# A change to a kernel

A Trainium2 kernel in raw Bass. Each change is traced through the code before it is run; then its result is given, and at the end why.

## The inputs

From the reference program:

~~~python
kernel_name = 'mk_lm_tower_d1_tok_ids2048_r4_e46c6d'
~~~

The reference program's inputs, by name, type and shape:

~~~text
x: int32 [16, 256]
L0_tok_emb_table: float32 [128, 512]
L0_tok_norm_weight: float32 [512]
L0_tok_proj_weight: float32 [512, 512]
L0_attn_Wq: float32 [512, 512]
L0_attn_Wk: float32 [512, 512]
L0_attn_Wv: float32 [512, 512]
L0_attn_Wo: float32 [512, 512]
L0_attn_gamma: float32 [32]
L0_attn_beta: float32 [32]
L0_ffn_SU_ug: float32 [512]
L0_ffn_SU_dp: float32 [2048]
L0_ffn_Wscale_ug: float32 [4096]
L0_ffn_Wscale_dp: float32 [512]
L0_ffn_W_up: float32 [2048, 512]
L0_ffn_W_gate: float32 [2048, 512]
L0_ffn_W_down: float32 [512, 2048]
~~~

## The kernel

This version passes the check below. Parts that the changes do not touch are left out, as marked.

~~~python
from contextlib import ExitStack
import concourse.bass as bass
from concourse import mybir
ALU = mybir.AluOpType
ACT = mybir.ActivationFunctionType
AX = mybir.AxisListType
F32 = mybir.dt.float32
F16 = mybir.dt.float16
I32 = mybir.dt.int32
U32 = mybir.dt.uint32
P = 128
SLOTS = 32
# ... lines 13 to 24 left out
NORM_BESIDE, SCALE_BESIDE = 2, 3
DIAG_BESIDE = {3: (6,), 5: (7,)}
BOUND_BESIDE, FIT_BESIDE = 4, 5
DOWN_ORDER = (3, 2, 0, 1)
MIXED_BEFORE = 2
MIX_BESIDE = (1, 2, 3, 4, 5, 6, 7, 8, 9, 10, 11, 12, 12, 13)
SUMS_AT = (4, 8, 12, 15)
ROWS_AT = (17, 19, 21, 23)
# ... lines 33 to 38 stand in the diff
def down_turns(p):
    return [p - UNITS_BESIDE] if UNITS_BESIDE <= p < UNITS_BESIDE + 16 else []
def down_evicts(p):
# ... lines 42 to 47 stand in the diff
    BATCH, SEQ = x.shape
    DH = gamma.shape[0]
    H = D // DH
    INTER = w_up.shape[0]
    DC = D // P
    FT = INTER // P
    T = 512
    NB = BATCH * SEQ // T
    QUADS = H // 4
    GROUPS = 2 * INTER // 512
    UNITS = GROUPS * DC
    D_UNITS = FT
    PARAMS = 8 * 16
    assert VOCAB == P and SEQ == 256 and D == 512 and DH == 32 and FT == 16 and T == 2 * SEQ
    x_rows = x.rearrange("(n s) t -> n (s t)", s=2)
    x_cols = x.rearrange("(n s) (c p) -> n p (s c)", s=2, p=P)
    out_rows = out.rearrange("(n s) (c p) d -> n (s c) p d", s=2, p=P)
    def rows(v, n):
        return v.rearrange("(a n) -> a n", a=1).broadcast_to([P, n])
    def in_rows(v):
        return v.rearrange("(c p) -> c p", p=P)
    ctx = ExitStack()
    with ctx:
        def sb(name, shape, dt=F32):
            return ctx.enter_context(nc.sbuf_tensor(name, shape, dt))
# ... lines 73 to 78 stand in the diff
        val = sb("val", [P, 2, H, DH + 1], F16)
        wo_t = sb("wo_t", [P, 2, DC, D], F16)
        c16 = sb("c16", [P, 640], F16)
        ident16, cum0, cum1 = c16[:, 0:128], c16[:, 128:384], c16[:, 384:512]
        iota_row = c16[:, 512:640]
        hada16 = sb("hada16", [P, P], F16)
        su_b = sb("su_b", [P, D])
        ccol = sb("ccol", [P, 3])
        eps_col, iota_col = ccol[:, 0:2], ccol[:, 2:3]
        hid = sb("hid", [P, 2, FT, T], F16)
        xT = sb("xT", [P, 2, DC, T], F16)
        h1 = sb("h1", [P, 2, 4, D])
        oT = sb("oT", [P, QUADS, 2, T], F16)
        prod = sb("prod", [P, 2, T])
# ... lines 93 to 102 stand in the diff
        sg = sb("sg", [P, T])
        x16 = sg[:, :].bitcast(F16).rearrange("p (l d) -> p l d", l=2)
        a32 = sb("a32", [P, T])
        h_row = sb("h_row", [P, D])
        o_out = [a32, a32, a32, h_row]
        o16 = h_row[:, :].bitcast(F16).rearrange("p (l d) -> p l d", l=2)
        zr = sb("zr", [P, 4, 4])
        bn = sb("bn", [P, 6])
        mv = sb("mv", [P, 2])
        ve = sb("ve", [P, 4])
        rstd = sb("rstd", [P, 4])
        mhalf = sb("mhalf", [P, 64])
        pc = sb("pc", [P, 52])
        su_d, ws_u, ws_g, ws_d = pc[:, 0:FT], pc[:, FT:2 * FT], pc[:, 2 * FT:3 * FT], pc[:, 3 * FT:3 * FT + DC]
        sc = sb("sc", [P, 2 * FT])
        kap = sb("kap", [P, FT])
        vn = sb("vn", [P, 16])
        gl = sb("gl", [P, 16])
# ... lines 121 to 123 left out
        HID = [words(hid[:, i // 2, 8 * (i % 2):8 * (i % 2) + 8, :].rearrange("p a b -> p (a b)")) for i in range(4)]
        GU = [words(wgu[:, n, :, :, :].rearrange("p a b c -> p (a b c)")) for n in range(GROUPS)]
        WD = [words(wd[:, i, :, :, :, :].rearrange("p q a b c -> p (q a b c)")) for i in range(DC)]
        OT, XT = [words(t[:, :, :, :].rearrange("p a b c -> p (a b c)")) for t in (oT, xT)]
        P16 = words(p16[:, :, :, :].rearrange("p a b c -> p (a b c)"))
# ... lines 129 to 136 left out
        raw = [v.rearrange("p (k i d) -> p k i d", k=DC, d=P) for v in GU]
        gb, stat = cnt[:, 0:64], cnt[:, 64:192]
# ... lines 139 to 147 left out
        banks = [ctx.enter_context(nc.psum_tensor(f"bank{i}", [P, 512], F32)) for i in range(8)]
        GATE, UP = banks[0:2], banks[2:4]
        Y = banks[0:4]
        PICK = banks[4:6]
        COUNT = banks[7]
        HEADS = [banks[6 + i][:, 0:8 * (DH + 1)].rearrange("p (i d) -> p i d", d=DH + 1) for i in range(2)]
        WOUT = banks[6:8]
# ... lines 155 to 158 left out
        VT, PROJ, QKV, QK_TURN, SCORE = banks[6], banks[7], [banks[7], banks[6], banks[1]], banks[4:6], banks[4:8]
        names = """c_land e_land nw_land p_land w_land0 w_land1 w_land2 w_land3 par_land h_stored
        gu_land0 gu_land1 gu_land2 gu_land3 gu_land4 gu_land5 gu_land6 gu_land7 d_land0 d_land1 d_land2 d_land3
        ids_land idc_land hrow_land stored
        dve_step pool_step
        emb_ss emb_n t_ready t_copied vt_ready vt_copied proj_ready tok_ready x1_ready qk_ready v_ready
        prm_ready prm_copied hada16_ready
        feat_ready score_ready a_sq a_hi a_lo v_hi v_lo wo_hi wo_lo wo_scale wo_sum
        wv_sq wv_ss wv_diag wo_sq pow_asked pow_given qk_turned qk_copied
# ... lines 168 to 173 stand in the diff
        xc_done xhada_ready xThi_done xT_done
        gate_ready up_ready silu_done a_done ah_done al_done y_ready y_done y_last_done""".split()
        S = {n: sem(n) for n in names}
        def column(n):
            return 4 * (n // 2) + FT * (n % 2)
        def pair_columns(v, g):
            return v[:, :].rearrange("p (w c) -> p w c", w=2)[:, :, 4 * g:4 * g + 4]
# ... lines 181 to 183 left out
        def _(sp):
# ... lines 185 to 192 left out
            def gu_load(n):
                w, g = (w_up if n % 2 else w_gate), n // 2
                for i in range(4):
                    rows_of_tile = w[512 * g + P * i:512 * g + P * i + P, :].rearrange("p (k d) -> p k d", k=DC)
                    nc.sync.dma_start(raw[n][:, :, i, :], rows_of_tile).then_inc(S[f"gu_land{n}"], 16)
# ... lines 198 to 201 left out
            nc.sync.dma_start(ids_b[:, :], x_rows[0:1, :].broadcast_to([P, T])).then_inc(S["ids_land"], 16)
            nc.sync.dma_start(ids_c[:, :], x_cols[0, :, :]).then_inc(S["idc_land"], 16)
            small_load(2)
            gu_load(0)
            gu_load(1)
            small_load(3)
            down_load(3)
            for n in range(2, GROUPS):
                gu_load(n)
            down_load(2)
            sp.wait_ge(S["qk_ready"], 1)
# ... lines 213 to 222 stand in the diff
                nc.sync.dma_start(ids_c[:, :], x_cols[n, :, :]).then_inc(S["idc_land"], 16)
            def o_turn(n, q):
                if n and q == 0:
                    sp.wait_ge(S["wo_ready"], 4 * n)
                sp.wait_ge(S["ol_done"], QUADS * n + q + 1)
                nc.sync.dma_start_transpose(oT[:, q, :, :].rearrange("p l (m t) -> p (l m) t", t=P),
                                            o16.rearrange("p l d -> p (l d)")).then_inc(S["oT_done"], 16)
            def x_turn(n, m):
                sp.wait_ge(S["xl_done"], 4 * n + m + 1)
                if n or m:
                    sp.wait_ge(S["xhada_ready"], 4 * n + m)
                nc.sync.dma_start_transpose(xn16.rearrange("p (k t) -> p k t", t=P),
                                            x16.rearrange("p l d -> p (l d)")).then_inc(S["xc_done"], 16)
# ... lines 236 to 247 stand in the diff
                    if m < 3:
                        sp.wait_ge(S["y_done"], 3 * b + m + 1)
                    else:
                        sp.wait_ge(S["y_last_done"], b + 1)
                    nc.sync.dma_start(out_rows[b, m, :, :], o_out[m][:, :])\
# ... lines 253 to 262 stand in the diff
                block_io(b, b + 2 if b + 2 < NB else None, b + 1 if b + 1 < NB else None)
            sp.wait_ge(S["stored"], 16 * 4 * NB)
            sp.wait_ge(S["h_stored"], 16)
        @block.gpsimd
        def _(pool):
            steps = [0]
            def link(ins):
# ... lines 270 to 286 left out
            power(vn[:, 4:8], vn[:, 0:4]).then_inc(S["wv_diag"], 1)
            for i in range(2):
                pool.wait_ge(S["pow_asked"], 4 + i)
                power(stat[:, 96 + 16 * i:112 + 16 * i], stat[:, 64 + 16 * i:80 + 16 * i]).then_inc(S["pow_given"], 1)
            pair_power(0)
            pool.wait_ge(S["wo_scale"], 2)
            power(red[:, 3:4], red[:, 2:3]).then_inc(S["wo_scale"], 1)
# ... lines 294 to 301 stand in the diff
                pool.wait_ge(S["h_stored"], 16)
                pool.wait_ge(S["idc_land"], 16)
                pool.wait_ge(S["score_ready"], 1)
                for m in range(4):
                    nc.gpsimd.indirect_dma_start(h1[:, 0, m, :], None, h_table,
                                                 bass.IndirectOffsetOnAxis(ids_c[:, m:m + 1].bitcast(U32), axis=0))\
                        .then_inc(S["hrow_land"], 16)
            first_rows()
            def attend(n, s):
                if s in SUMS_AT:
                    q = SUMS_AT.index(s)
                    pool.wait_ge(S["oh_done"], QUADS * n + q + 1)
                    nc.gpsimd.tensor_tensor(o16[:, 1, :], wide[:, :], o16[:, 0, :], ALU.subtract)\
                        .then_inc(S["ol_done"], 1)
                if s in ROWS_AT and not first(n):
                    m = ROWS_AT.index(s)
                    pool.wait_ge(S["h_stored"], 16)
                    pool.wait_ge(S["wo_ready"], 4 * n + 1)
                    pool.wait_ge(S["h1_done"], 4 * n + m)
                    nc.gpsimd.indirect_dma_start(h_row[:, :], None, h_table,
                                                 bass.IndirectOffsetOnAxis(ids_c[:, m:m + 1].bitcast(U32), axis=0))\
                        .then_inc(S["hrow_land"], 16)
                if s in WO_AT:
                    m = WO_AT.index(s)
                    pool.wait_ge(S["ve_done"], 4 * n + m + 1)
                    power(rstd[:, m:m + 1], ve[:, m:m + 1]).then_inc(S["rstd_done"], 1)
            def feed(b, s):
                if s < FT:
                    pool.wait_ge(S["ah_done"], FT * b + s + 1)
                    nc.gpsimd.tensor_tensor(hid[:, 1, s, :], a32[:, :], hid[:, 0, s, :], ALU.subtract)\
# ... lines 332 to 337 stand in the diff
                if s == BOUND_AT + 2:
                    bound_power(0)
            def pair(b, s):
                if s:
                    product(b + 1, s)
# ... lines 343 to 352 stand in the diff
                if s == BOUND_BESIDE + 1:
# ... lines 354 to 360 stand in the diff
                feed(NB - 1, s)
        @block.vector
        def _(dve):
            steps = [0]
            def link(ins):
                steps[0] += 1
                ins.then_inc(S["dve_step"], 1)
                dve.wait_ge(S["dve_step"], steps[0])
            def power_of_two(dst, src):
                return nc.vector.tensor_scalar(dst.bitcast(U32), src.bitcast(U32), EXPONENT, None, ALU.bitwise_and)
            def butterfly(t, v):
                nc.vector.tensor_tensor(t[:, :, 0, :], v[:, :, 0, :], v[:, :, 1, :], ALU.add)
                return nc.vector.tensor_tensor(t[:, :, 1, :], v[:, :, 0, :], v[:, :, 1, :], ALU.subtract)
# ... lines 374 to 383 left out
            def group_diag(n):
# ... lines 385 to 387 left out
                elif n == 1:
                    dve.wait_ge(S["t_ready"], 16)
                nc.vector.tensor_tensor(gu_diags[n], ident.rearrange("p (a b) -> p a b", a=1).broadcast_to([P, 4, P]),
                                        rn[:, c].rearrange("p (a b) -> p a b", b=1).broadcast_to([P, 4, P]), ALU.mult)\
                    .then_inc(S["gu_diag"], 1)
            def unit(u, bank):
                dve.wait_ge(S["w_hi"], u + 1)
                nc.vector.tensor_tensor(wgu[:, u // 4, u % 4, 1, :], bank[:, :], wgu[:, u // 4, u % 4, 0, :],
                                        ALU.subtract).then_inc(S["w_lo"], 1)
            def down_mix(k):
# ... lines 398 to 402 left out
                elif k > MIXED_BEFORE and k % 4 == 0:
# ... lines 404 to 407 left out
                link(nc.vector.tensor_tensor(v[:, :, 1, :], v[:, :, 0, :], v[:, :, 1, :], ALU.subtract))
                nc.vector.scalar_tensor_tensor(v[:, :, 0, :], v[:, :, 0, :], 2.0, v[:, :, 1, :], ALU.mult, ALU.subtract)\
                    .then_inc(S["d_mix"], 1)
            def down_unit(v):
# ... lines 412 to 414 left out
                nc.vector.scalar_tensor_tensor(w[:, 1, :], D_HADA[:, :], s_w[:, half:half + 1], w[:, 0, :],
                                               ALU.mult, ALU.subtract).then_inc(S["d_lo"], 1)
# ... lines 417 to 420 left out
            def half_terms(i):
                c, cu = slice(8 * i, 8 * i + 8), slice(FT + 8 * i, FT + 8 * i + 8)
# ... lines 423 to 432 left out
            def half_scale(i):
                dve.wait_ge(S["bound_pow"], i + 1)
                c, cu = slice(8 * i, 8 * i + 8), slice(FT + 8 * i, FT + 8 * i + 8)
# ... lines 436 to 450 left out
                link(nc.vector.tensor_scalar(s_w, s_w, 2.0 ** 9, None, ALU.mult))
                link(nc.vector.tensor_tensor(gl[:, 12:13], gl[:, 12:13], gl[:, 8:9], ALU.mult))
                link(nc.vector.reciprocal(gl[:, 15:16], gl[:, 12:13]))
                nc.vector.tensor_scalar(k_d, gl[:, 15:16], 2.0 ** -24 / INTER ** 0.5, None, ALU.mult).then_inc(S["bound_done"], 1)
            def down_scale():
                dve.wait_ge(S["turned"], UNITS)
                for i in range(4):
# ... lines 458 to 474 stand in the diff
            link(nc.vector.memset(ones, 1.0))
            nc.vector.memset(val[:, 0, :, DH:DH + 1], 1.0)
            nc.vector.memset(val[:, 1, :, DH:DH + 1], 0.0).then_inc(S["v_lo"], 1)
            dve.wait_ge(S["emb_ss"], 1)
            nc.vector.tensor_scalar(stat[:, 0:1], stat[:, 10:11], 1.0 / D, 1e-6, ALU.mult, ALU.add).then_inc(S["pow_asked"], 1)
            dve.wait_ge(S["nw_land"], 16)
            dve.wait_ge(S["pow_given"], 1)
# ... lines 482 to 485 left out
            nc.vector.tensor_scalar(stat[:, 2:3], stat[:, 11:12], 1.0 / D, 1e-6, ALU.mult, ALU.add).then_inc(S["pow_asked"], 1)
# ... lines 487 to 491 left out
            nc.vector.tensor_scalar(stat[:, 4:5], mv[:, 1:2], 1e-5, None, ALU.add).then_inc(S["pow_asked"], 1)
            dve.wait_ge(S["pow_given"], 3)
            nc.vector.tensor_scalar(x1, h_tok, mv[:, 0:1], stat[:, 5:6], ALU.subtract, ALU.mult).then_inc(S["x1_ready"], 1)
# ... lines 495 to 498 left out
            def heads(v, n=H):
                return v.rearrange("p (h d) -> p h d", d=DH)
            def wide_row(v):
                return v.rearrange("p (a d) -> p a d", a=1).broadcast_to([P, H, DH])
            def per_head(v):
                return v.rearrange("p (h a) -> p h a", a=1).broadcast_to([P, H, DH])
            def features(i):
# ... lines 506 to 509 left out
                link(nc.vector.tensor_tensor(heads(b), heads(a), wide_row(gb[:, 32:64]), ALU.add))
                link(nc.vector.reduce_sum(mean, heads(b), AX.X))
                link(nc.vector.tensor_scalar(mean, mean, 1.0 / DH, None, ALU.mult))
                link(nc.vector.tensor_tensor(heads(a), heads(b), per_head(mean), ALU.subtract))
                link(nc.vector.tensor_tensor(b, a, a, ALU.mult))
                link(nc.vector.reduce_sum(var, heads(b), AX.X))
                nc.vector.tensor_scalar(var, var, 1.0 / DH, 1e-5, ALU.mult, ALU.add).then_inc(S["pow_asked"], 1)
# ... lines 517 to 526 left out
            for rt in range(DC):
                last = nc.vector.tensor_scalar(v_diag[:, rt, :], ident, vn[:, 4 + rt:5 + rt], None, ALU.mult)
            last.then_inc(S["wv_diag"], 1)
# ... lines 530 to 538 left out
            att_v = att[:, :, :, :].rearrange("p l (q j) v -> p l j q v", j=4)
            for j in range(4):
                dve.wait_ge(S["a_hi"], j + 1)
                nc.vector.scalar_tensor_tensor(att_v[:, 1, j, :, :], sq[:, j, :].rearrange("p (q v) -> p q v", v=P), 32.0,
                                               att_v[:, 0, j, :, :], ALU.mult, ALU.subtract).then_inc(S["a_lo"], 1)
            dve.wait_ge(S["v_hi"], 1)
            nc.vector.scalar_tensor_tensor(val[:, 1, :, 0:DH], heads(QKV[2][:, :]), V_TOP, val[:, 0, :, 0:DH],
                                           ALU.mult, ALU.subtract).then_inc(S["v_lo"], 1)
# ... lines 547 to 552 left out
                link(power_of_two(gl[:, 2:3], red[:, 3:4]))
                link(nc.vector.tensor_scalar(vn[:, 0:4], vn[:, 8:12], gl[:, 2:3], 2.0 ** 15, ALU.mult, ALU.mult))
                link(nc.vector.reciprocal(gl[:, 4:5], gl[:, 2:3]))
                nc.vector.tensor_scalar(k_o, gl[:, 4:5], 2.0 ** -15 / V_TOP, None, ALU.mult).then_inc(S["wo_scale"], 1)
            def wo_low(k):
                dve.wait_ge(S["wo_hi"], k + 1)
                nc.vector.scalar_tensor_tensor(wo_t[:, 1, k, :], TURN_SMALL[16 + k][:, :], vn[:, k:k + 1], wo_t[:, 0, k, :],
                                               ALU.mult, ALU.subtract).then_inc(S["wo_lo"], 1)
# ... lines 561 to 573 stand in the diff
                    dve.wait_ge(S["heads_ready"], i + 1)
                    for k in range(2):
                        z = HEADS[k][:, :, DH:DH + 1].rearrange("p (m h) a -> p m (h a)", m=2)
                        last = nc.vector.tensor_tensor(zr[:, 2 * k:2 * k + 2, :], z,
                                                       eps_col.rearrange("p (m a) -> p m a", a=1).broadcast_to([P, 2, 4]),
                                                       ALU.add)
                    last.then_inc(S["den_done"], 1)
# ... lines 581 to 584 left out
                    for k in range(2):
                        last = nc.vector.tensor_tensor(
                            wide[:, 256 * k:256 * k + 256].rearrange("p (i d) -> p i d", d=DH), HEADS[k][:, :, 0:DH],
                            zr[:, 2 * k:2 * k + 2, :].rearrange("p m (h a) -> p (m h) a", a=1).broadcast_to([P, 8, DH]),
                            ALU.mult)
                    last.then_inc(S["o_done"], 1)
                if s in X_LOW_AT:
                    m = X_LOW_AT.index(s)
                    i = 4 * n + m
                    dve.wait_ge(S["xh_done"], i + 1)
                    nc.vector.scalar_tensor_tensor(x16[:, 1, :], wide[:, :], rstd[:, m:m + 1], x16[:, 0, :],
                                                   ALU.mult, ALU.subtract).then_inc(S["xl_done"], 1)
                if s in X_MIX_AT:
                    m = X_MIX_AT.index(s)
# ... lines 599 to 601 left out
                    nc.vector.tensor_tensor(xT[:, 1, :, c], PICK[1][:, :].rearrange("p (k t) -> p k t", t=P), xT[:, 0, :, c],
                                            ALU.subtract).then_inc(S["xT_done"], 1)
                if s in WO_AT:
                    m = WO_AT.index(s)
                    i = 4 * n + m
                    dve.wait_ge(S["wo_ready"], i + 1)
                    dve.wait_ge(S["hrow_land"], 64 if isinstance(n, int) and n == 0 else 16 * (i + 1))
                    row = h1[:, n % 2, m, :] if isinstance(n, int) else h1[:, bass.ds(n % 2, 1), m, :].rearrange("p a d -> p (a d)")
                    resid = row if isinstance(n, int) and n == 0 else h_row[:, :]
                    nc.vector.scalar_tensor_tensor(row, WOUT[m % 2][:, :], k_o, resid, ALU.mult, ALU.add)\
# ... lines 612 to 619 left out
                    nc.vector.tensor_scalar(ve[:, m:m + 1], mv[:, 1:2], 1e-5, None, ALU.add).then_inc(S["ve_done"], 1)
                    dve.wait_ge(S["xl_done"], i)
                    dve.wait_ge(S["ol_done"], QUADS * n + QUADS)
                    nc.vector.scalar_tensor_tensor(wide[:, :], row, mv[:, 0:1], su_b[:, :], ALU.subtract, ALU.mult)\
# ... lines 624 to 628 left out
            def feed(b, s, bank):
                if s < FT:
                    i = FT * b + s
# ... lines 632 to 637 left out
            def finish(b, m):
                i = 4 * b + m
                dve.wait_ge(S["y_ready"], i + 1)
                if m:
                    dve.wait_ge(S["stored"], 16 * i)
                nc.vector.scalar_tensor_tensor(o_out[m][:, :], Y[m][:, :], k_d,
                                               h1[:, bass.ds(b % 2, 1), m, :].rearrange("p a d -> p (a d)"),
                                               ALU.mult, ALU.add).then_inc(S["y_done" if m < 3 else "y_last_done"], 1)
# ... lines 646 to 711 left out
            with dve.Fori(1, NB - 1) as b:
# ... lines 713 to 724 left out
            for s in range(SLOTS):
                feed(NB - 1, s, UP[s % 2])
            for m in range(4):
                finish(NB - 1, m)
        @block.scalar
        def _(act):
            squares = {}
            def square_sum(dst, src, name, unused=sg[:, :], **kw):
                if squares:
                    act.wait_ge(S[squares["last"]], squares[squares["last"]])
                squares[name] = squares.get(name, 0) + 1
                squares["last"] = name
                out = unused if len(src.shape) == 2 else unused.rearrange("p (k d) -> p k d", d=src.shape[2])
                nc.scalar.activation(out, src, ACT.Square, accum_out=dst, **kw).then_inc(S[name], 1)
            def copy(dst, src, **kw):
                return nc.scalar.activation(dst, src, ACT.Copy, **kw)
            def gu_square(n, i):
# ... lines 742 to 745 left out
                square_sum(ss[:, column(n) + i:column(n) + i + 1], raw[n][:, :, i, :], "gu_ss",
# ... lines 747 to 755 left out
            def unit(u, bank):
                act.wait_ge(S["turned"], u + 1)
                copy(wgu[:, u // 4, u % 4, 0, :], bank[:, :]).then_inc(S["w_hi"], 1)
# ... lines 759 to 765 left out
            def small_copy(u):
                act.wait_ge(S["t_ready"], u + 1)
                copy(small_t[u // 4][:, u % 4, :], TURN_SMALL[u][:, :]).then_inc(S["t_copied"], 1)
            act.wait_ge(S["vt_ready"], 1)
            copy(xTf, VT[:, :]).then_inc(S["vt_copied"], 1)
# ... lines 771 to 777 left out
            nc.scalar.dma_start(h_table, h_tok).then_inc(S["h_stored"], 16)
            act.wait_ge(S["vt_ready"], 2)
            copy(xTf, VT[:, :]).then_inc(S["vt_copied"], 1)
# ... lines 781 to 788 left out
            def qk_copy(i):
                act.wait_ge(S["qk_turned"], i + 1)
                copy(qkT[:, 512 * i:512 * i + 512], QK_TURN[i][:, :]).then_inc(S["qk_copied"], 1)
# ... lines 792 to 799 left out
            act.wait_ge(S["h_stored"], 16)
            act.wait_ge(S["score_ready"], 1)
            att_v = att[:, :, :, :].rearrange("p l (q j) v -> p l j q v", j=4)
            for j in range(4):
                nc.scalar.activation(sq[:, j, :], SCORE[j][:, :], ACT.Square).then_inc(S["a_sq"], 1)
                act.wait_ge(S["a_sq"], j + 1)
                copy(att_v[:, 0, j, :, :], sq[:, j, :].rearrange("p (q v) -> p q v", v=P), scale=32.0).then_inc(S["a_hi"], 1)
            act.wait_ge(S["v_ready"], 1)
            copy(val[:, 0, :, 0:DH], QKV[2][:, :].rearrange("p (h d) -> p h d", d=DH), scale=V_TOP).then_inc(S["v_hi"], 1)
            def wo_high(k):
                if k == 0:
                    act.wait_ge(S["wo_scale"], 4)
                act.wait_ge(S["t_ready"], 17 + k)
                copy(wo_t[:, 0, k, :], TURN_SMALL[16 + k][:, :], scale=vn[:, k:k + 1]).then_inc(S["wo_hi"], 1)
            def product(n, s):
                if s == 0:
                    act.wait_ge(S["count_ready"], n + 1)
                    act.wait_ge(S["p_done"], H * n)
                    copy(cnt[:, :], COUNT[:, :]).then_inc(S["count_copied"], 1)
# ... lines 819 to 827 stand in the diff
                    act.wait_ge(S["o_done"], QUADS * n + q + 1)
                    if not (isinstance(n, int) and n == 0 and q == 0):
                        act.wait_ge(S["oT_done"], 16 * (QUADS * n + q))
                    copy(o16[:, 0, :], wide[:, :]).then_inc(S["oh_done"], 1)
                if s in X_MIX_AT:
                    m = X_MIX_AT.index(s)
                    act.wait_ge(S["xhada_ready"], 4 * n + m + 1)
                    if m == 0:
                        act.wait_ge(S["up_ready"], FT * n)
                    copy(xT[:, 0, :, m * P:(m + 1) * P], PICK[1][:, :].rearrange("p (k t) -> p k t", t=P))\
                        .then_inc(S["xThi_done"], 1)
            def x_high(n, s):
                if s - 1 in WO_AT:
                    m = WO_AT.index(s - 1)
                    act.wait_ge(S["xm_done"], 4 * n + m + 1)
                    act.wait_ge(S["rstd_done"], 4 * n + m + 1)
                    if not (isinstance(n, int) and n == 0 and m == 0):
                        act.wait_ge(S["xc_done"], 16 * (4 * n + m))
                    copy(x16[:, 0, :], wide[:, :], scale=rstd[:, m:m + 1]).then_inc(S["xh_done"], 1)
            def down_copy(v):
# ... lines 848 to 850 left out
                copy(wt[:, v % 2, :], D_TURN[:, :]).then_inc(S["d_copied"], 1)
            def down_unit(v):
# ... lines 853 to 855 left out
                half = v % 4 // 2
                copy(wd[:, DOWN_ORDER[v // 4], v % 4, 0, :, :].rearrange("p f d -> p (f d)"), D_HADA[:, :],
                     scale=s_w[:, half:half + 1]).then_inc(S["d_hi"], 1)
            def feed(b, s, bank, between=()):
                if s < FT:
                    i = FT * b + s
                    act.wait_ge(S["gate_ready"], i + 1)
# ... lines 863 to 868 stand in the diff
                x_high(0, s)
                product(0, s)
                if s < 2:
                    wo_high(2 * s)
                    wo_high(2 * s + 1)
                for u in units_of_slot(s):
                    unit(u, TURN[u % 4])
# ... lines 876 to 884 left out
            for s in range(SLOTS):
# ... lines 886 to 907 left out
                elif s < 6:
                    down_square(2 + (s - 2) // 2, 2 * (s % 2))
                    down_square(2 + (s - 2) // 2, 2 * (s % 2) + 1)
            act.wait_ge(S["y_ready"], 4)
            act.wait_ge(S["stored"], 64)
            with act.Fori(1, NB - 1) as b:
# ... lines 914 to 922 left out
                act.wait_ge(S["y_ready"], 4 * b + 4)
                act.wait_ge(S["stored"], 64 * b + 64)
            for s in range(SLOTS):
                feed(NB - 1, s, GATE[s % 2])
                feed_high(NB - 1, s)
        @block.tensor
        def _(pe):
            mm = nc.tensor.matmul
            def turn(bank, pieces, rights, done):
                for i in range(4):
                    if rights is None:
                        last = nc.tensor.transpose(bank[:, i * P:(i + 1) * P], pieces(i), ident)
                    else:
                        last = mm(bank[:, i * P:(i + 1) * P], pieces(i), rights(i), start=True, stop=True)
                last.then_inc(done, 1)
            def split_mm(dst, w, v, first, final):
                mm(dst, w[0], v[0], start=first, stop=False)
                mm(dst, w[0], v[1], start=False, stop=False)
                return mm(dst, w[1], v[0], start=False, stop=final)
            def turn_unit(u, bank):
# ... lines 943 to 945 left out
                turn(bank, lambda i: raw[n][:, k, i, :], lambda i: gu_diags[n][:, i, :], S["turned"])
# ... lines 947 to 955 left out
            def bound_sum(i):
                pe.wait_ge(S["bound_asked"], i + 1)
                mm(SUMS[:, i:i + 1], ones, st4[:, 8 + i:9 + i], start=True, stop=True).then_inc(S["bound_sum"], 1)
# ... lines 959 to 968 left out
            def down_hada(v):
# ... lines 970 to 974 left out
                mm(D_HADA[:, :], hada, wt[:, v % 2, :], start=True, stop=True).then_inc(S["d_hada"], 1)
# ... lines 976 to 1000 left out
            for k in range(DC):
                last = mm(PROJ[:, :], xTf[:, k * P:(k + 1) * P], small_t[0][:, k, :], start=(k == 0), stop=(k == DC - 1))
            last.then_inc(S["proj_ready"], 1)
# ... lines 1004 to 1010 left out
            for i in range(2):
                pe.wait_ge(S["t_copied"], 8 + 4 * i)
                for k in range(DC):
                    last = mm(QKV[i][:, :], xTf[:, k * P:(k + 1) * P], small_t[1 + i][:, k, :],
                              start=(k == 0), stop=(k == DC - 1))
                last.then_inc(S["qk_ready"], 1)
# ... lines 1017 to 1026 left out
            for q in range(QUADS):
                for j in range(4):
                    r = slice(DH * j, DH * j + DH)
                    last = mm(SCORE[j][:, q * P:(q + 1) * P], qkT[r, q * P:(q + 1) * P],
                              qkT[r, 512 + q * P:512 + (q + 1) * P], start=True, stop=True)
            last.then_inc(S["score_ready"], 1)
            small_unit(15)
            pe.wait_ge(S["t_copied"], 16)
            for k in range(DC):
                last = mm(QKV[2][:, :], xTf[:, k * P:(k + 1) * P], small_t[3][:, k, :], start=(k == 0), stop=(k == DC - 1))
            last.then_inc(S["v_ready"], 1)
            pe.wait_ge(S["prm_copied"], 1)
# ... lines 1039 to 1044 stand in the diff
                    if isinstance(n, int) and n == 0:
# ... lines 1046 to 1063 stand in the diff
                    q = SUMS_AT.index(s)
                    pe.wait_ge(S["pl_done"], H * n + 4 * q + 4)
                    if not (isinstance(n, int) and n == 0 and q == 0):
                        pe.wait_ge(S["o_done"], QUADS * n + q)
                    if q == 0:
                        pe.wait_ge(S["count_copied"], n + 1)
                    for m in range(4):
                        for j in range(4):
# ... lines 1072 to 1078 stand in the diff
                    m = X_MIX_AT.index(s)
                    pe.wait_ge(S["xc_done"], 16 * (4 * n + m + 1))
                    pe.wait_ge(S["xT_done"], 4 * n + m)
                    if isinstance(n, int) and n == 0 and m == 0:
                        pe.wait_ge(S["hada16_ready"], 1)
                    mm(PICK[1][:, :], hada16[:, :], xn16[:, 0:512], start=True, stop=False)
                    mm(PICK[1][:, :], hada16[:, :], xn16[:, 512:1024], start=False, stop=True).then_inc(S["xhada_ready"], 1)
                if s in WO_AT:
                    m = WO_AT.index(s)
                    if m == 0:
                        pe.wait_ge(S["oT_done"], 16 * (QUADS * n + QUADS))
# ... lines 1090 to 1093 left out
                    for k in range(DC):
                        last = split_mm(WOUT[m % 2][:, :], [oT[:, k, i, c] for i in range(2)],
                                        [wo_t[:, i, k, :] for i in range(2)], k == 0, k == DC - 1)
                    last.then_inc(S["wo_ready"], 1)
            def feed_half(s, half, bank, done):
                n = 2 * (s // 4) + half
                c = slice(P * (s % 4), P * (s % 4) + P)
                for k in range(DC):
                    last = split_mm(bank[:, :], [wgu[:, n, k, l, c] for l in range(2)],
                                    [xT[:, l, k, :] for l in range(2)], k == 0, k == DC - 1)
                last.then_inc(done, 1)
            def feed_down(b, s):
                m, part = (s - FT) // 4, (s - FT) % 4
                if m == 0:
                    pe.wait_ge(S["al_done"], FT * b + 4 * part + 4)
                    if part == 0:
                        pe.wait_ge(S["silu_done"], FT * b + FT - 1)
                        pe.wait_ge(S["a_done"], FT * b + FT - 1)
                if m == 1 and part == 0:
                    pe.wait_ge(S["a_done"], FT * b + FT)
                c = slice(m * P, m * P + P)
                for f in range(4 * part, 4 * part + 4):
                    last = split_mm(Y[m][:, :].rearrange("p (a d) -> p a d", d=P), [hid[:, l, f, c] for l in range(2)],
                                    [wd[:, :, f // 4, l, f % 4, :] for l in range(2)], f == 0, f == FT - 1)
                if part == 3:
                    last.then_inc(S["y_ready"], 1)
            def feed(b, s):
                if s < FT:
                    i = FT * b + s
                    if s == 0:
                        pe.wait_ge(S["xT_done"], 4 * b + 4)
                    if s == 1 and isinstance(b, int):
# ... lines 1126 to 1149 left out
            for s in range(SLOTS):
                if s < FT:
                    if s == 0:
                        pe.wait_ge(S["xT_done"], 4)
# ... lines 1154 to 1179 left out
                else:
                    if s == FT:
                        down_hada(15)
                    if s < FT + 4:
                        pe.wait_ge(S["d_lo"], 13 + s - FT)
# ... lines 1185 to 1187 left out
            with pe.Fori(1, NB - 1) as b:
# ... lines 1189 to 1192 left out
            for s in range(SLOTS):
                feed(NB - 1, s)
# ... lines 1195 to 1197 left out
def constants(seq):
# ... lines 1199 to 1206 left out
    half = np.concatenate([ident, causal[:P], causal[P:, P:], np.tile(np.arange(P), (P, 1))], axis=1)
    column = np.concatenate([(1e-5 * A_TOP * weight).reshape(-1, P).T, np.arange(P)[:, None]], axis=1)
    return {"c_square": np.concatenate([ident, hada], axis=1), "c_half": half.astype(np.float16),
            "c_column": column.astype(np.float32)}
def kernel(**inputs):
# ... lines 1212 to 1219 left out
    for name, a in given.items():
        arrays[f"in_{name}"] = a
        args.append(nc.dram_tensor(f"in_{name}", a.shape, mybir.dt.from_np(a.dtype), kind="ExternalInput").ap())
    shape = (batch, seq, given["L0_tok_emb_table"].shape[1])
    out = nc.dram_tensor("out", shape, F32, kind="ExternalOutput").ap()
    tower(nc, *args, out)
    return run_bass_kernel_spmd(nc, [arrays], core_ids=[0]).results[0]["out"]
~~~

## The check

Each version is built for the chip and then run in the instruction-level simulator with its race detector on. The run must end, and the outputs must be finite and agree with the reference within bounds. A version can fail by a data race, a semaphore race, a deadlock, NaN or inf, wrong values, a read of memory that it has not written, or a refusal by the build. The simulator fills memory that was never written with NaN and refuses most reads of bytes that still belong to an earlier tile.

## Change 1, to the kernel above

~~~diff
--- before.py
+++ after.py
@@ -33,6 +33,7 @@
 WO_AT = (18, 20, 22, 24)
 X_LOW_AT = (20, 22, 24, 26)
 X_MIX_AT = (23, 25, 27, 29)
+NEXT_AT = (12, 14, 18, 25)
 def units_of_slot(s):
     first = sum(UNITS_IN_SLOT[:s])
     return list(range(first, first + UNITS_IN_SLOT[s]))
@@ -42,6 +43,12 @@
     return [p - UNITS_BESIDE - 1] if UNITS_BESIDE < p <= UNITS_BESIDE + 16 else []
 def units_beside(p):
     return [BEFORE + p] if p < UNITS_BESIDE else []
+def fetched(n, q, m):
+    if q == 0:
+        return 0, 10 * (n - 1) + m
+    if m % 2 == 0:
+        return 0, 10 * (n - 1) + 4 + 2 * (q - 1) + m // 2
+    return 1, 6 * (n - 1) + 2 * (q - 1) + m // 2
 def tower(nc, x, emb, norm_w, proj_w, wq, wk, wv, wo, gamma, beta, su_ug, su_dp, wsc_ug, wsc_dp,
           w_up, w_gate, w_down, c_square, c_half, c_column, out):
     VOCAB, D = emb.shape
@@ -73,6 +80,7 @@
         def sem(name):
             return ctx.enter_context(nc.semaphore(name))
         h_table = nc.dram_tensor("h_table", [VOCAB, D], F32, kind="Internal").ap()
+        att_tables = [nc.dram_tensor(f"att_table{q}", [VOCAB, 8 * P], F16, kind="Internal").ap() for q in range(QUADS)]
         wgu = sb("wgu", [P, GROUPS, DC, 2, 512], F16)
         wd = sb("wd", [P, DC, FT // 4, 2, 4, P], F16)
         att = sb("att", [P, 2, H, P], F16)
@@ -93,10 +101,15 @@
         x_mid = prod[:, 0, :]
         xn16 = prod[:, 1, :].bitcast(F16)
         p16 = sb("p16", [P, 2, 4, T], F16)
-        onehot = p16[:, 1, 3, :].rearrange("p (c v) -> p c v", c=4)
+        onehot0 = p16[:, 1, 3, :].rearrange("p (c v) -> p c v", c=4)
         cnt = sb("cnt", [P, T])
         onehotT = sb("onehotT", [P, T], F16)
+        onehot = onehotT[:, :].rearrange("p (c v) -> p c v", c=4)
+        p_even = att[:, :, :, :].rearrange("p l h v -> p (l h v)").rearrange("p (l j t) -> p l j t", l=2, j=4)
+        PB = [p_even, p16]
         ids_b = sb("ids_b", [P, T], I32)
+        stages = [ids_b[:, :].bitcast(F16), hid[:, 0, FT - 2:FT, :].rearrange("p a b -> p (a b)")]
+        ids_p = sb("ids_p", [P, 4], I32)
         ids_c = sb("ids_c", [P, 4], I32)
         ids_f = sb("ids_f", [P, 4])
         wide = sb("wide", [P, D])
@@ -168,6 +181,7 @@
         gu_ss gu_rn gu_pow gu_diag turned w_hi w_lo
         d_ss d_mix d_diag sc_ready bound_asked bound_sum bound_low bound_pow bound_done
         d_turned d_copied d_hada d_hi d_lo
+        tab_stored idp_land pg_land0 pg_land1 pt_land0 pt_land1 ps_done
         onehotT_ready onehot_ready count_ready count_copied picked p_done ph_done pl_done
         heads_ready den_done rden_done o_done oh_done ol_done oT_done
         wo_ready h1_done bn_done mv_done ve_done rstd_done xs_done xa_done xm_done xh_done xl_done
@@ -213,10 +227,24 @@
             down_load(0)
             sp.wait_ge(S["qk_ready"], 2)
             down_load(1)
-            def load_ids_rows(n):
+            def store_tables():
+                sp.wait_ge(S["a_lo"], 4)
+                for q in range(QUADS):
+                    nc.sync.dma_start(att_tables[q].rearrange("t (l h v) -> t l h v", l=2, v=P),
+                                      att[:, :, 4 * q:4 * q + 4, :]).then_inc(S["tab_stored"], 16)
+            def load_gather_ids(n):
                 sp.wait_ge(S["c_land"], 16)
-                sp.wait_ge(S["onehotT_ready"], n)
-                nc.sync.dma_start(ids_b[:, :], x_rows[n:n + 1, :].broadcast_to([P, T])).then_inc(S["ids_land"], 16)
+                nc.sync.dma_start(ids_p[:, :], x_cols[n, :, :]).then_inc(S["idp_land"], 16)
+            def p_turn(n, q, m):
+                way, g = fetched(n, q, m)
+                sp.wait_ge(S[f"pg_land{way}"], 16 * g + 16)
+                if n == 1 and q == 0 and m == 0:
+                    sp.wait_ge(S["tab_stored"], 64)
+                    sp.wait_ge(S["picked"], H)
+                if m == 0 and (n, q) != (1, 0):
+                    sp.wait_ge(S["heads_ready"], QUADS * n + q - 1)
+                nc.sync.dma_start_transpose(PB[q % 2][:, :, :, m * P:(m + 1) * P].rearrange("p l j t -> p (l j) t"),
+                                            stages[way]).then_inc(S[f"pt_land{way}"], 16)
             def load_ids_columns(n):
                 sp.wait_ge(S["c_land"], 16)
                 sp.wait_ge(S["hrow_land"], 64 * n)
@@ -236,12 +264,21 @@
             def block_io(b, n, turning):
                 for q in range(QUADS):
                     if turning is not None:
+                        for m in range(4):
+                            if q < 3:
+                                p_turn(turning, q + 1, m)
+                            elif turning < NB - 1 and m < 2:
+                                p_turn(turning + 1, 0, m)
+                        if q == 2 and turning < NB - 1:
+                            load_gather_ids(turning + 1)
                         o_turn(turning, q)
+                if turning is not None and turning < NB - 1:
+                    p_turn(turning + 1, 0, 2)
                 if turning is not None:
                     x_turn(turning, 0)
                 for m in range(4):
-                    if n is not None and m == 2:
-                        load_ids_rows(n)
+                    if m == 3 and turning is not None and turning < NB - 1:
+                        p_turn(turning + 1, 0, 3)
                     if n is not None and m == 3:
                         load_ids_columns(n)
                     sp.wait_ge(S["c_land"], 16)
@@ -253,10 +290,17 @@
                         .then_inc(S["stored"], 16)
                     if turning is not None and m < 3:
                         x_turn(turning, m + 1)
-            load_ids_rows(1)
+            load_gather_ids(1)
+            store_tables()
             for q in range(QUADS):
+                if q == 3:
+                    for m in range(2):
+                        p_turn(1, 0, m)
                 o_turn(0, q)
+            p_turn(1, 0, 2)
             for m in range(4):
+                if m == 3:
+                    p_turn(1, 0, 3)
                 x_turn(0, m)
             load_ids_columns(1)
             for b in range(NB):
@@ -294,8 +338,29 @@
             def product(n, h):
                 if h < H:
                     pool.wait_ge(S["ph_done"], H * n + h + 1)
-                    nc.gpsimd.tensor_tensor(p16[:, 1, h % 4, :], prod[:, h % 2, :], p16[:, 0, h % 4, :], ALU.subtract)\
+                    p = p16 if first(n) else PB[h // 4 % 2]
+                    nc.gpsimd.tensor_tensor(p[:, 1, h % 4, :], prod[:, h % 2, :], p[:, 0, h % 4, :], ALU.subtract)\
                         .then_inc(S["pl_done"], 1)
+            def gather(n, q, m):
+                way, g = fetched(n, q, m)
+                pool.wait_ge(S["h_stored"], 16)
+                pool.wait_ge(S["idp_land"], 16 * n)
+                if first(n - 1) and q == 0:
+                    if m == 0:
+                        pool.wait_ge(S["tab_stored"], 64)
+                        pool.wait_ge(S["onehotT_ready"], 1)
+                if way == 1 and q == 1 and m == 1 and not first(n - 1):
+                    pool.wait_ge(S["y_ready"], 4 * n - 4)
+                if not (first(n - 1) and m == way and q == way):
+                    pool.wait_ge(S[f"pt_land{way}"], 16 * g)
+                nc.gpsimd.indirect_dma_start(stages[way], None, att_tables[q],
+                                             bass.IndirectOffsetOnAxis(ids_p[:, m:m + 1].bitcast(U32), axis=0))\
+                    .then_inc(S[f"pg_land{way}"], 16)
+            def fetch(n, s):
+                if s < H - 4:
+                    gather(n, s // 4 + 1, s % 4)
+                elif s in NEXT_AT and not (isinstance(n, int) and n == NB - 1):
+                    gather(n + 1, 0, NEXT_AT.index(s))
             def first(n):
                 return isinstance(n, int) and n == 0
             def first_rows():
@@ -332,6 +397,8 @@
                         .then_inc(S["al_done"], 1)
             for s in range(SLOTS):
                 product(0, s)
+                if s in NEXT_AT:
+                    gather(1, 0, NEXT_AT.index(s))
                 attend(0, s)
                 if s in NORM_AT:
                     pair_power(NORM_AT[s])
@@ -343,10 +410,12 @@
                 feed(b, s)
                 if s == 0:
                     product(b + 1, s)
+                fetch(b + 1, s)
                 attend(b + 1, s)
             for s in range(SLOTS):
                 feed(0, s)
                 product(1, s)
+                fetch(1, s)
                 attend(1, s)
                 if s == NORM_BESIDE:
                     pair_power(3)
@@ -354,7 +423,7 @@
                     bound_power(1)
                 if s == FIT_BESIDE + 1:
                     bound_power(2)
-            with pool.Fori(1, NB - 1) as b:
+            for b in range(1, NB - 1):
                 for s in range(SLOTS):
                     pair(b, s)
             for s in range(SLOTS):
@@ -458,17 +527,20 @@
                     last = nc.vector.tensor_scalar(d_diag[:, i, :], ident, ws_d[:, i:i + 1], None, ALU.mult)
                 last.then_inc(S["d_diag"], 1)
             def ids(n):
-                dve.wait_ge(S["ids_land"], 16 * (n + 1))
-                dve.wait_ge(S["picked"], H * n)
-                nc.vector.tensor_scalar(onehotT[:, :], ids_b[:, :], iota_col, None, ALU.is_equal)\
-                    .then_inc(S["onehotT_ready"], 1)
+                zero = isinstance(n, int) and n == 0
+                if zero:
+                    dve.wait_ge(S["ids_land"], 16)
+                    nc.vector.tensor_scalar(onehotT[:, :], ids_b[:, :], iota_col, None, ALU.is_equal)\
+                        .then_inc(S["onehotT_ready"], 1)
+                else:
+                    dve.wait_ge(S["picked"], H)
+                    dve.wait_ge(S["count_ready"], n)
                 dve.wait_ge(S["idc_land"], 16 * (n + 1))
                 dve.wait_ge(S["onehot_ready"], 2 * n)
                 nc.vector.tensor_copy(ids_f[:, :], ids_c[:, :]).then_inc(S["onehot_ready"], 1)
                 dve.wait_ge(S["onehot_ready"], 2 * n + 1)
-                dve.wait_ge(S["heads_ready"], QUADS * n)
                 for c in range(4):
-                    last = nc.vector.tensor_scalar(onehot[:, c, :], iota_row, ids_f[:, c:c + 1], None, ALU.is_equal)
+                    last = nc.vector.tensor_scalar((onehot0 if zero else onehot)[:, c, :], iota_row, ids_f[:, c:c + 1], None, ALU.is_equal)
                 last.then_inc(S["onehot_ready"], 1)
             dve.wait_ge(S["c_land"], 16)
             nc.vector.tensor_copy(hada16[:, :], hada).then_inc(S["hada16_ready"], 1)
@@ -561,13 +633,29 @@
             def product(n, s):
                 if s < H:
                     i = H * n + s
-                    dve.wait_ge(S["picked"], i + 1)
-                    if s == 0:
-                        dve.wait_ge(S["count_copied"], n + 1)
-                    if not (isinstance(n, int) and i < 2):
+                    if isinstance(n, int) and n == 0:
+                        dve.wait_ge(S["picked"], i + 1)
+                        if s == 0:
+                            dve.wait_ge(S["count_copied"], n + 1)
+                        if i >= 2:
+                            dve.wait_ge(S["pl_done"], i - 1)
+                        nc.vector.tensor_tensor(prod[:, s % 2, :], PICK[s % 2][:, :], cnt[:, :], ALU.mult)\
+                            .then_inc(S["p_done"], 1)
+                    else:
+                        raw = PB[s // 4 % 2]
+                        if s % 4 == 0:
+                            for way in range(2 if s else 1):
+                                dve.wait_ge(S[f"pt_land{way}"], 16 * fetched(n, s // 4, 2 + way if s else 3)[1] + 16)
+                        if s == 1:
+                            dve.wait_ge(S["xhada_ready"], 4 * n)
                         dve.wait_ge(S["pl_done"], i - 1)
-                    nc.vector.tensor_tensor(prod[:, s % 2, :], PICK[s % 2][:, :], cnt[:, :], ALU.mult)\
-                        .then_inc(S["p_done"], 1)
+                        nc.vector.tensor_tensor(prod[:, s % 2, :], raw[:, 0, s % 4, :], raw[:, 1, s % 4, :], ALU.add)\
+                            .then_inc(S["ps_done"], 1)
+                        if s == 0:
+                            dve.wait_ge(S["count_copied"], n + 1)
+                        dve.wait_ge(S["ps_done"], i - H + 1)
+                        nc.vector.tensor_tensor(prod[:, s % 2, :], prod[:, s % 2, :], cnt[:, :], ALU.mult)\
+                            .then_inc(S["p_done"], 1)
             def attend(n, s):
                 if s in SUMS_AT:
                     i = QUADS * n + SUMS_AT.index(s)
@@ -819,9 +907,10 @@
                 if s < H:
                     i = H * n + s
                     act.wait_ge(S["p_done"], i + 1)
-                    if s % 4 == 0:
-                        act.wait_ge(S["heads_ready"], QUADS * n + s // 4)
-                    copy(p16[:, 0, s % 4, :], prod[:, s % 2, :]).then_inc(S["ph_done"], 1)
+                    zero = isinstance(n, int) and n == 0
+                    if zero and s % 4 == 0:
+                        act.wait_ge(S["heads_ready"], s // 4)
+                    copy((p16 if zero else PB[s // 4 % 2])[:, 0, s % 4, :], prod[:, s % 2, :]).then_inc(S["ph_done"], 1)
             def attend(n, s):
                 if s in SUMS_AT:
                     q = SUMS_AT.index(s)
@@ -863,6 +952,8 @@
                     nc.scalar.activation(sg[:, :], bank[:, :], ACT.Silu, scale=sc[:, s:s + 1]).then_inc(S["silu_done"], 1)
             def feed_high(b, s):
                 if s < FT:
+                    if s == FT - 2 and not (isinstance(b, int) and b == NB - 1):
+                        act.wait_ge(S["pt_land1"], 96 * (b + 1))
                     act.wait_ge(S["a_done"], FT * b + s + 1)
                     copy(hid[:, 0, s, :], a32[:, :]).then_inc(S["ah_done"], 1)
             for s in range(SLOTS):
@@ -1039,6 +1130,8 @@
             pe.wait_ge(S["wo_scale"], 1)
             mm(SUMS[:, 0:2], ones, st4[:, 4:6], start=True, stop=True).then_inc(S["wo_sum"], 1)
             def attend(n, s):
+                zero = isinstance(n, int) and n == 0
+                tokens = onehot0 if zero else onehot
                 if s == 0:
                     pe.wait_ge(S["onehot_ready"], 2 * n + 2)
                     pe.wait_ge(S["h1_done"], 4 * n)
@@ -1046,18 +1139,15 @@
                         pe.wait_ge(S["a_sq"], 4)
                     for i in range(2):
                         c = SEQ * i
-                        mm(COUNT[:, c:c + SEQ], onehot[:, 2 * i, :], cum0, start=True, stop=False)
-                        last = mm(COUNT[:, c + P:c + SEQ], onehot[:, 2 * i + 1, :], cum1, start=False, stop=True)
+                        mm(COUNT[:, c:c + SEQ], tokens[:, 2 * i, :], cum0, start=True, stop=False)
+                        last = mm(COUNT[:, c + P:c + SEQ], tokens[:, 2 * i + 1, :], cum1, start=False, stop=True)
                     last.then_inc(S["count_ready"], 1)
-                for h in (0, 1) if s == 0 else (s + 1,) if s + 1 < H else ():
-                    i = H * n + h
+                for h in () if not zero else (0, 1) if s == 0 else (s + 1,) if s + 1 < H else ():
                     if h == 0:
-                        pe.wait_ge(S["onehotT_ready"], n + 1)
+                        pe.wait_ge(S["onehotT_ready"], 1)
                         pe.wait_ge(S["a_lo"], 4)
-                    if h < 2:
-                        pe.wait_ge(S["xT_done"], 4 * n)
-                    if not (isinstance(n, int) and i < 2):
-                        pe.wait_ge(S["p_done"], i - 1)
+                    if h >= 2:
+                        pe.wait_ge(S["p_done"], h - 1)
                     mm(PICK[h % 2][:, :], att[:, 0, h, :], onehotT[:, :], start=True, stop=False)
                     mm(PICK[h % 2][:, :], att[:, 1, h, :], onehotT[:, :], start=False, stop=True).then_inc(S["picked"], 1)
                 if s in SUMS_AT:
@@ -1072,7 +1162,7 @@
                             for w, p in ((0, 0), (1, 0), (0, 1)):
                                 first = m % 2 == 0 and j == 0 and w == 0 and p == 0
                                 final = m % 2 == 1 and j == 3 and p == 1
-                                last = mm(HEADS[m // 2][:, 4 * (m % 2) + j, :], p16[:, p, j, m * P:(m + 1) * P],
+                                last = mm(HEADS[m // 2][:, 4 * (m % 2) + j, :], (p16 if zero else PB[q % 2])[:, p, j, m * P:(m + 1) * P],
                                           val[:, w, 4 * q + j, :], start=first, stop=final, skip_group_check=True)
                     last.then_inc(S["heads_ready"], 1)
                 if s in X_MIX_AT:
~~~

### Trace

**Step 1. Hunks in diff order.**
- Constants: `NEXT_AT` and `fetched(n, q, m)`, which numbers the gathers of two ways.
- Memory: four DRAM `att_tables`. `onehot0` keeps the old bytes in `p16`, and `onehot` moves onto `onehotT`. `p_even` lies over `att`. `stages` lie over `ids_b` and `hid[:, 0, 14:16]`. `ids_p` is new, 16 bytes per partition.
- Seven new semaphores.
- SP: `store_tables`, `load_gather_ids`, `p_turn`, and a new order in `block_io` and the prologue.
- Pool: `PB` in `product`, `gather`, `fetch`; the middle `Fori` becomes a Python loop.
- Vector: `ids`, and `product` as sum then multiply.
- Scalar: destination `PB`; a `pt_land1` wait in `feed_high`.
- Tensor: the pick matmuls run only for block 0, and the tokens move.

**Step 2. Values and shapes.** Row t of table q is `att[t, l, 4q+j, v]`, 2·4·128 = 1024 F16. `ids_b` bitcast is 512·2 = 1024, and the `hid` view is 2·512 = 1024. Gathering by `ids_p[:, m]` puts token 128m+p on partition p. The transpose gives `[v, (l j), token]`, written to columns m·128 onward. The old matmul gave `att[id, h, v]` at `[v, token]`, so the content is the same. `p_even` needs 2·4·512 = 4096, and `att` holds 2·16·128 = 4096. Its l and j merge, since l steps 4T. The sum of high and low in fp32 repeats the two accumulated matmuls. The dtype is two-byte, the target is SBUF and the issuer is SP, as the Trainium skill's DMA page requires of a DMA transpose.

**Step 3. Gather numbering.** Way 0 for n=1: q=0 gives 0..3; (1,0),(1,2),(2,0),(2,2),(3,0),(3,2) give 4..9; n=2 starts at 10. Way 1 for n=1 gives 0..5, n=2 starts at 6. Pool issues q=0 at slots 12, 14, 18, 25 of the block before, then slots 0..11, in that same order. Each gather waits `pt_land{way} >= 16*g`, and each turn waits `pg_land{way} >= 16*g+16`. Could two DMAs on one count mix their increments? Only one gather and one turn per way is ever open, so every 16 belongs to one DMA.

**Step 4. Prologue on SP.** `store_tables` waits `a_lo` 4, which follows `a_hi`. Pool's first gather waits `tab_stored` 64 and `onehotT_ready` 1, so the DRAM rows have landed and `ids_b` is free. `p_turn(1,0,0)` overwrites `att`: it waits `tab_stored` 64 and `picked` 16. Does this stall? Pool slot 12 issues the gather before `ol_done` 3; SP passes `o_turn(0,2)` and waits `picked` 16. That pick needs `p_done` 14, which needs `pl_done` 12, given at pool slot 11. Pool slot 14 waits for this turn and gets it. Turn 1 precedes `o_turn(0,3)`, whose `ol_done` 4 comes at slot 15. Turn 2 needs slot 18, before any `xl_done` of slot 20. Turn 3 sits after `x_turn(0,2)` (slot 24) and needs slot 25. No cycle appears.

**Step 5. A middle block n, SP against pool.** At q=0 SP issues turns (n,1,0..3), fed by pool slots 0..3, before `o_turn(n,0)`, whose `ol_done` is slot 4. Pool slot 6 needs turn (n,2,0), which needs `heads_ready` 4n+1 from tensor slot 4 and pool slot 4; both exist. Slot 10 needs (n,3,0), after `ol_done` of slot 8 and heads 4n+2. Slot 12 needs `idp_land` 16(n+1): `load_gather_ids` stands before `o_turn(n,2)`, so it does not need slot 12's own `ol_done`. Slot 14 needs (n+1,0,0), after slot 12. Slot 25 needs turn (n+1,0,2), placed before `x_turn(n,0)`. Turn (n+1,0,3) follows `y_done` for m=2, and the next block's slot 0 needs it. Would vector start that slot before its finishes? Its loop body is left out, but scalar ends each trip on `stored` 64b+64, so the previous block's outputs must already be stored before scalar feeds vector again.

**Step 6. Reuse of the planes.** `p16` serves q=1 and 3, `p_even` q=0 and 2. Turn (n,1) waits heads 4n (previous q=3), (n,2) waits 4n+1, (n,3) waits 4n+2, (n+1,0) waits 4n+3. Each is exactly the last reader of its plane. (1,0) is exempt, and step 4 covers it. Vector at slot 4 waits the turns m=2 on way 0 and m=3 on way 1; counts are serial, so m=0 and 1 are covered. At slot 0, m=3 on way 0 covers all four.

Scalar then overwrites `[:, 0, s % 4]` after `p_done`, and vector had waited `ps_done` for the read of those bytes. That wait also covers the same-engine read-after-write in the in-place multiply, which the Trainium skill's VectorE page says the DRAIN does not make safe.

**Step 7. `prod` without the pick waits.** Slot 0 writes `prod[:, 0]`, once `x_mid`; `pl_done` 16n-1 covers head 14. The x chain leads through `xm_done` to `xh_done`, which vector itself waits. Slot 1 writes `prod[:, 1]`, which is `xn16`: transposed in by SP and read by tensor. `dve.wait_ge(S["xhada_ready"], 4 * n)` closes it, and `pl_done` 16n covers head 15.

**Step 8. One-hots.** For n ≥ 1 the tokens overwrite `onehotT`. Its readers are block 0's picks (`picked` 16) and the previous count (`count_ready` n); both are waited. The dropped heads wait belonged to bytes in `p16` no longer written here. Tensor still waits `onehot_ready` 2n+2, and `COUNT` still waits `h1_done` 4n. `PICK[1]` in the mix still waits `xT_done`.

**Step 9. `ids_p`.** The reload for n+1 follows turns (n,3,2) and (n,3,3), so SP has seen both ways' last gathers land. The old indices are no longer read.

**Step 10. `hid[:, 0, 14:16]` as a stage.** For n ≥ 2, gather (n,1,1) waits `y_ready` 4n-4, all down matmuls of block n-2. Scalar's slot 14 of b waits `pt_land1` 96(b+1), six turns per block, and the last block is exempt; at b=NB-2 the total is 96(NB-1), which is reached. The turn is due from slot 11, so slot 14 does not stall in a cycle. For n=1 no such wait exists. Setup also aliases `hid` through `HID`, and those users are left out. Pool has by then waited `ah_done` 2 in `feed(0, 1)`, after scalar's wo work. Whether some diagonal still lives in rows 14 and 15 cannot be read here.

**Step 11. Loops and build.** Pool's unrolled trips pass ints; `first(n)` stays false for n ≥ 1. In the `Fori` of other engines `fetched` only adds and multiplies an expression, of the kind `i - 1` already is. The `isinstance` guard in `feed_high` keeps a loop value waiting. In SBUF the change adds `ids_p`, 16 bytes per partition; it also adds seven semaphores.

**Step 12. Weighing.** No printed line breaks. The riskiest new access is the way-1 gather into `hid` rows 14 and 15; `pool.wait_ge(S["y_ready"], 4 * n - 4)` and scalar's `pt_land1` wait close it for running blocks, leaving only block 1's first use against unseen setup scratch. A pass is forecast, with a race there as the leading alternative.

Verdict before the run: it passes the check (chance of passing: 74 in 100).

### Result

The version passed the check. It also gave the right result on a Trainium2 chip.

## Why change 1 passed

A near version deadlocked:

~~~text
DeadlockException: Deadlock detected!
simulate(): machine quiescent with 12 timeline(s) still parked — deadlock:
  Core 0: PL waits for SP, SP waits for PL.
  The program has branches, so an instruction said to be still to come may never run.
  Core 0: PL is stuck at I-906 (EventSemaphore, just before kernel.py:356): idp_land (Sem183) is 16 and must be >= 32. SP I-174 (DMACopy, kernel.py:237) would add 16, but comes 1 instruction after I-172, where SP is stuck; 5 more instructions would add to it.
[cut]
~~~

From that version to this one:

~~~diff
--- before.py
+++ after.py
@@ -265,6 +265,4 @@
                 for q in range(QUADS):
                     if turning is not None:
-                        if q == 3 and turning < NB - 1:
-                            load_gather_ids(turning + 1)
                         for m in range(4):
                             if q < 3:
@@ -272,4 +270,6 @@
                             elif turning < NB - 1 and m < 2:
                                 p_turn(turning + 1, 0, m)
+                        if q == 2 and turning < NB - 1:
+                            load_gather_ids(turning + 1)
                         o_turn(turning, q)
                 if turning is not None and turning < NB - 1:
~~~

The easiest place to break is the reload of `ids_p` for the next block. Pool runs `fetch(b + 1, s)` before `attend(b + 1, s)`. At slot 12 it therefore issues `gather(n + 1, 0, 0)`, which waits `idp_land` for 16(n+1). Only afterwards does the same slot give `ol_done` 4n+3, because `SUMS_AT[2]` is 12.

SP needs that `ol_done` inside `o_turn(n, 2)`. The near version placed `load_gather_ids(turning + 1)` under `q == 3`, so after that turn. Pool waited for the load, and the load stood behind a wait on Pool. The message agrees: `idp_land` is 16 and must be >= 32, so n = 1, and the SP copy that would add 16 comes just after the instruction where SP is stuck. It does not name SP's wait; `ol_done` >= 7 is likely.

In this version `if q == 2 and turning < NB - 1:` loads before `o_turn(turning, q)`. The turns ahead of it use gathers of slots 8 to 11, and `ol_done` up to slot 8, so nothing needs slot 12. The load also follows the `pg_land` waits of `p_turn(n, 3, 2)` and `p_turn(n, 3, 3)`, so no gather still reads the old `ids_p`. The deciding rule comes from the code's order on two in-order queues, and the message confirms it.

The trace in hindsight. The forecast was right. Step 5 decided it: the load "stands before `o_turn(n,2)`, so it does not need slot 12's own `ol_done`", exactly the cycle of the near run; step 9 closed the other side of the move. Recounted: `ol_done` 4n+3 at slot 12, 96 per block on `pt_land1`, `pl_done` 12 at Pool slot 11, seven semaphores. Step 10 left block 1's first gather into `hid` rows 14 and 15 open against left-out setup users; the pass shows no race there in the checked run, and the chip gave the right result. Step 5's answer on vector's start, step 7's `x_mid` chain and step 11's expression claim leaned partly on left-out lines or on likeness.

To carry over. When a load is added to a queue that also waits on its consumer's engine, compare both program orders: the load must stand before any wait whose increment the consumer gives only after using the load, and still after the last read of the old bytes.
